# Causal mask of the self-attention stage shared between VectorE and TensorE, with a bf16 three-part mask table and a relocated scratch buffer

A Trainium2 kernel in raw Bass, reviewed for correctness before it was run.

## The reference

~~~python
import numpy as np
import jax
import jax.numpy as jnp
def _softmax(x, axis=-1):
    return jax.nn.softmax(x, axis=axis)
def _gelu(x):
    return jax.nn.gelu(x, approximate=True)
def _silu(x):
    return jax.nn.silu(x)
def _sigmoid(x):
    return jax.nn.sigmoid(x)
def _layernorm(x, axis=-1, eps=1e-05):
    m = jnp.mean(x, axis=axis, keepdims=True)
    v = jnp.var(x, axis=axis, keepdims=True)
    return (x - m) / jnp.sqrt(v + eps)
def _scatter_add(tgt, idx, src, axis=0):
    return tgt.at[idx].add(src)
def _segment_sum(src, seg, n):
    return jax.ops.segment_sum(src, seg, n)
kernel_name = 'mk_xattn_seq_d2_seqx_r4_b6f3cc'
def setup_inputs(seed: int=0):
    np.random.seed(seed)
    _w = jnp.asarray
    def _rec_inputs():
        import jax
        import jax.numpy as jnp
        _rk = jax.random.key(seed)
        x = 7.22e-05 + 1 * jax.random.normal(jax.random.fold_in(_rk, 1), (8, 512, 256), jnp.float32)
        _lenS = 512 - jax.random.randint(jax.random.fold_in(_rk, 7), (8,), 0, max(1, 512 // 4) + 1, jnp.int32)
        _lenS2 = 1601 - jax.random.randint(jax.random.fold_in(_rk, 8), (8,), 0, max(1, 1601 // 4) + 1, jnp.int32)
        _ctx_1024P = jax.random.normal(jax.random.fold_in(_rk, 11), (8, 16, 256), jnp.float32)
        _ctx_1024c = jax.random.dirichlet(jax.random.fold_in(_rk, 511), 0.3 * jnp.ones((16,), jnp.float32), (8, 1601))
        _ctx_1024t = jnp.einsum('bsk,bkd->bsd', _ctx_1024c, _ctx_1024P)
        _ctx_1024t = _ctx_1024t * jax.lax.rsqrt(jnp.mean(jnp.square(_ctx_1024t)) + 1e-12) * 0.953939
        ctx_1024 = 4.13588e-05 + 0.999923 * (_ctx_1024t + 0.3 * jax.random.normal(jax.random.fold_in(_rk, 611), (8, 1601, 256), jnp.float32))
        _validS = jnp.arange(512)[None, :] < _lenS[:, None]
        _validS2 = jnp.arange(1601)[None, :] < _lenS2[:, None]
        _causal = jnp.tril(jnp.ones((512, 512), dtype=bool))
        mask_SxS_fc0 = jnp.where(jnp.broadcast_to(_causal[:, :], (512, 512)), 0.0, -1000000000.0).astype(jnp.float32)
        return (x, ctx_1024, mask_SxS_fc0)
    x, ctx_1024, mask_SxS_fc0 = _rec_inputs()
    def _L0_xattn_setup():
        import jax, jax.numpy as jnp
        import numpy as np
        D_MODEL = 256
        NUM_HEADS = 16
        HEAD_DIM = D_MODEL // NUM_HEADS
        EPS = 1e-06
        def rmsnorm(x, w):
            xf = x.astype(jnp.float32)
            n = xf * jax.lax.rsqrt(jnp.mean(xf * xf, axis=-1, keepdims=True) + EPS)
            return (n * w.astype(jnp.float32)).astype(x.dtype)
        key = jax.random.key(seed)
        ks = jax.random.split(key, 8)
        B, S, K = (4, 512, 512)
        s = 1.0 / np.sqrt(D_MODEL)
        return {'x': jax.random.normal(ks[0], (B, S, D_MODEL), jnp.float32), 'kv': jax.random.normal(ks[1], (B, K, D_MODEL), jnp.float32), 'wq': jax.random.normal(ks[2], (D_MODEL, D_MODEL), jnp.float32) * s, 'wk': jax.random.normal(ks[3], (D_MODEL, D_MODEL), jnp.float32) * s, 'wv': jax.random.normal(ks[4], (D_MODEL, D_MODEL), jnp.float32) * s, 'wo': jax.random.normal(ks[5], (D_MODEL, D_MODEL), jnp.float32) * s, 'bo': jnp.zeros((D_MODEL,), jnp.float32), 'gq': jnp.ones((D_MODEL,), jnp.float32), 'gkv': jnp.ones((D_MODEL,), jnp.float32)}
    _L0_xattn_all = _L0_xattn_setup()
    _L0_xattn_in = {k: v for k, v in _L0_xattn_all.items() if k in ('wq', 'wk', 'wv', 'wo', 'bo', 'gq', 'gkv')}
    del _L0_xattn_all
    def _L1_xattn_setup():
        import jax, jax.numpy as jnp
        import numpy as np
        B, QL, KVL = (4, 256, 375)
        D, H, MLP = (256, 16, 1024)
        DH = D // H
        EPS = 1e-05
        NEG = -1000000000.0
        def layernorm(x, w, b):
            m = jnp.mean(x, axis=-1, keepdims=True)
            v = jnp.mean((x - m) ** 2, axis=-1, keepdims=True)
            return (x - m) / jnp.sqrt(v + EPS) * w + b
        def gelu_exact(x):
            return x * 0.5 * (1.0 + jax.lax.erf(x * np.float32(0.7071067811865476)))
        def mha(xq, xkv, qw, qb, kw, vw, vb, ow, ob, mask=None):
            nb, ql = (xq.shape[0], xq.shape[1])
            kl = xkv.shape[1]
            q = xq @ qw.T + qb
            k = xkv @ kw.T
            v = xkv @ vw.T + vb
            scale = np.float32(DH ** (-0.25))
            q = q.reshape(nb, ql, H, DH) * scale
            k = k.reshape(nb, kl, H, DH) * scale
            v = v.reshape(nb, kl, H, DH)
            logits = jnp.einsum('bqhd,bkhd->bhqk', q, k)
            if mask is not None:
                logits = logits + mask[:ql, :kl]
            p = jax.nn.softmax(logits, axis=-1)
            o = jnp.einsum('bhqk,bkhd->bqhd', p, v).reshape(nb, ql, H * DH)
            return o @ ow.T + ob
        key = jax.random.key(seed)
        ks = jax.random.split(key, 20)
        s = 0.02
        inp = {'x': jax.random.normal(ks[0], (B, QL, D), jnp.float32), 'xa': jax.random.normal(ks[1], (B, KVL, D), jnp.float32), 'mask': jnp.where(jnp.tril(jnp.ones((QL, QL), bool)), 0.0, NEG).astype(jnp.float32), 'attn_ln_w': jnp.ones((D,), jnp.float32), 'attn_ln_b': jnp.zeros((D,), jnp.float32), 'q_w': jax.random.normal(ks[2], (D, D), jnp.float32) * s, 'q_b': jnp.zeros((D,), jnp.float32), 'k_w': jax.random.normal(ks[3], (D, D), jnp.float32) * s, 'v_w': jax.random.normal(ks[4], (D, D), jnp.float32) * s, 'v_b': jnp.zeros((D,), jnp.float32), 'o_w': jax.random.normal(ks[5], (D, D), jnp.float32) * s, 'o_b': jnp.zeros((D,), jnp.float32), 'cross_ln_w': jnp.ones((D,), jnp.float32), 'cross_ln_b': jnp.zeros((D,), jnp.float32), 'cq_w': jax.random.normal(ks[6], (D, D), jnp.float32) * s, 'cq_b': jnp.zeros((D,), jnp.float32), 'ck_w': jax.random.normal(ks[7], (D, D), jnp.float32) * s, 'cv_w': jax.random.normal(ks[8], (D, D), jnp.float32) * s, 'cv_b': jnp.zeros((D,), jnp.float32), 'co_w': jax.random.normal(ks[9], (D, D), jnp.float32) * s, 'co_b': jnp.zeros((D,), jnp.float32), 'mlp_ln_w': jnp.ones((D,), jnp.float32), 'mlp_ln_b': jnp.zeros((D,), jnp.float32), 'fc1_w': jax.random.normal(ks[10], (MLP, D), jnp.float32) * s, 'fc1_b': jnp.zeros((MLP,), jnp.float32), 'fc2_w': jax.random.normal(ks[11], (D, MLP), jnp.float32) * s, 'fc2_b': jnp.zeros((D,), jnp.float32)}
        return inp
    _L1_xattn_all = _L1_xattn_setup()
    _L1_xattn_in = {k: v for k, v in _L1_xattn_all.items() if k in ('attn_ln_w', 'attn_ln_b', 'q_w', 'q_b', 'k_w', 'v_w', 'v_b', 'o_w', 'o_b', 'cross_ln_w', 'cross_ln_b', 'cq_w', 'cq_b', 'ck_w', 'cv_w', 'cv_b', 'co_w', 'co_b', 'mlp_ln_w', 'mlp_ln_b', 'fc1_w', 'fc1_b', 'fc2_w', 'fc2_b')}
    del _L1_xattn_all
    return {'x': x, 'ctx_1024': ctx_1024, 'mask_SxS_fc0': mask_SxS_fc0, 'L0_xattn_wq': _L0_xattn_in['wq'], 'L0_xattn_wk': _L0_xattn_in['wk'], 'L0_xattn_wv': _L0_xattn_in['wv'], 'L0_xattn_wo': _L0_xattn_in['wo'], 'L0_xattn_bo': _L0_xattn_in['bo'], 'L0_xattn_gq': _L0_xattn_in['gq'], 'L0_xattn_gkv': _L0_xattn_in['gkv'], 'L1_xattn_attn_ln_w': _L1_xattn_in['attn_ln_w'], 'L1_xattn_attn_ln_b': _L1_xattn_in['attn_ln_b'], 'L1_xattn_q_w': _L1_xattn_in['q_w'], 'L1_xattn_q_b': _L1_xattn_in['q_b'], 'L1_xattn_k_w': _L1_xattn_in['k_w'], 'L1_xattn_v_w': _L1_xattn_in['v_w'], 'L1_xattn_v_b': _L1_xattn_in['v_b'], 'L1_xattn_o_w': _L1_xattn_in['o_w'], 'L1_xattn_o_b': _L1_xattn_in['o_b'], 'L1_xattn_cross_ln_w': _L1_xattn_in['cross_ln_w'], 'L1_xattn_cross_ln_b': _L1_xattn_in['cross_ln_b'], 'L1_xattn_cq_w': _L1_xattn_in['cq_w'], 'L1_xattn_cq_b': _L1_xattn_in['cq_b'], 'L1_xattn_ck_w': _L1_xattn_in['ck_w'], 'L1_xattn_cv_w': _L1_xattn_in['cv_w'], 'L1_xattn_cv_b': _L1_xattn_in['cv_b'], 'L1_xattn_co_w': _L1_xattn_in['co_w'], 'L1_xattn_co_b': _L1_xattn_in['co_b'], 'L1_xattn_mlp_ln_w': _L1_xattn_in['mlp_ln_w'], 'L1_xattn_mlp_ln_b': _L1_xattn_in['mlp_ln_b'], 'L1_xattn_fc1_w': _L1_xattn_in['fc1_w'], 'L1_xattn_fc1_b': _L1_xattn_in['fc1_b'], 'L1_xattn_fc2_w': _L1_xattn_in['fc2_w'], 'L1_xattn_fc2_b': _L1_xattn_in['fc2_b']}
def reference(x, ctx_1024, mask_SxS_fc0, L0_xattn_wq, L0_xattn_wk, L0_xattn_wv, L0_xattn_wo, L0_xattn_bo, L0_xattn_gq, L0_xattn_gkv, L1_xattn_attn_ln_w, L1_xattn_attn_ln_b, L1_xattn_q_w, L1_xattn_q_b, L1_xattn_k_w, L1_xattn_v_w, L1_xattn_v_b, L1_xattn_o_w, L1_xattn_o_b, L1_xattn_cross_ln_w, L1_xattn_cross_ln_b, L1_xattn_cq_w, L1_xattn_cq_b, L1_xattn_ck_w, L1_xattn_cv_w, L1_xattn_cv_b, L1_xattn_co_w, L1_xattn_co_b, L1_xattn_mlp_ln_w, L1_xattn_mlp_ln_b, L1_xattn_fc1_w, L1_xattn_fc1_b, L1_xattn_fc2_w, L1_xattn_fc2_b):
    import jax
    import jax.numpy as jnp
    def _L0_xattn_ref(x, kv, wq, wk, wv, wo, bo, gq, gkv):
        import jax, jax.numpy as jnp
        import numpy as np
        D_MODEL = 256
        NUM_HEADS = 16
        HEAD_DIM = D_MODEL // NUM_HEADS
        EPS = 1e-06
        def rmsnorm(x, w):
            xf = x.astype(jnp.float32)
            n = xf * jax.lax.rsqrt(jnp.mean(xf * xf, axis=-1, keepdims=True) + EPS)
            return (n * w.astype(jnp.float32)).astype(x.dtype)
        B, S, _ = x.shape
        K = kv.shape[1]
        xn = rmsnorm(x, gq)
        kvn = rmsnorm(kv, gkv)
        q = (xn @ wq.T).reshape(B, S, NUM_HEADS, HEAD_DIM)
        k = (kvn @ wk.T).reshape(B, K, NUM_HEADS, HEAD_DIM)
        v = (kvn @ wv.T).reshape(B, K, NUM_HEADS, HEAD_DIM)
        scale = HEAD_DIM ** (-0.5)
        scores = jnp.einsum('bshd,bkhd->bhsk', q, k) * scale
        attn = jax.nn.softmax(scores, axis=-1)
        o = jnp.einsum('bhsk,bkhd->bshd', attn, v).reshape(B, S, D_MODEL)
        out = o @ wo.T + bo
        return xn + out
    def _L1_xattn_ref(x, xa, mask, attn_ln_w, attn_ln_b, q_w, q_b, k_w, v_w, v_b, o_w, o_b, cross_ln_w, cross_ln_b, cq_w, cq_b, ck_w, cv_w, cv_b, co_w, co_b, mlp_ln_w, mlp_ln_b, fc1_w, fc1_b, fc2_w, fc2_b):
        import jax, jax.numpy as jnp
        import numpy as np
        B, QL, KVL = (4, 256, 375)
        D, H, MLP = (256, 16, 1024)
        DH = D // H
        EPS = 1e-05
        NEG = -1000000000.0
        def layernorm(x, w, b):
            m = jnp.mean(x, axis=-1, keepdims=True)
            v = jnp.mean((x - m) ** 2, axis=-1, keepdims=True)
            return (x - m) / jnp.sqrt(v + EPS) * w + b
        def gelu_exact(x):
            return x * 0.5 * (1.0 + jax.lax.erf(x * np.float32(0.7071067811865476)))
        def mha(xq, xkv, qw, qb, kw, vw, vb, ow, ob, mask=None):
            nb, ql = (xq.shape[0], xq.shape[1])
            kl = xkv.shape[1]
            q = xq @ qw.T + qb
            k = xkv @ kw.T
            v = xkv @ vw.T + vb
            scale = np.float32(DH ** (-0.25))
            q = q.reshape(nb, ql, H, DH) * scale
            k = k.reshape(nb, kl, H, DH) * scale
            v = v.reshape(nb, kl, H, DH)
            logits = jnp.einsum('bqhd,bkhd->bhqk', q, k)
            if mask is not None:
                logits = logits + mask[:ql, :kl]
            p = jax.nn.softmax(logits, axis=-1)
            o = jnp.einsum('bhqk,bkhd->bqhd', p, v).reshape(nb, ql, H * DH)
            return o @ ow.T + ob
        h = layernorm(x, attn_ln_w, attn_ln_b)
        x = x + mha(h, h, q_w, q_b, k_w, v_w, v_b, o_w, o_b, mask=mask)
        h = layernorm(x, cross_ln_w, cross_ln_b)
        x = x + mha(h, xa, cq_w, cq_b, ck_w, cv_w, cv_b, co_w, co_b, mask=None)
        h = layernorm(x, mlp_ln_w, mlp_ln_b)
        h = gelu_exact(h @ fc1_w.T + fc1_b)
        x = x + (h @ fc2_w.T + fc2_b)
        return x
    x = _L0_xattn_ref(x, ctx_1024, L0_xattn_wq, L0_xattn_wk, L0_xattn_wv, L0_xattn_wo, L0_xattn_bo, L0_xattn_gq, L0_xattn_gkv)
    x = _L1_xattn_ref(x, ctx_1024, mask_SxS_fc0, L1_xattn_attn_ln_w, L1_xattn_attn_ln_b, L1_xattn_q_w, L1_xattn_q_b, L1_xattn_k_w, L1_xattn_v_w, L1_xattn_v_b, L1_xattn_o_w, L1_xattn_o_b, L1_xattn_cross_ln_w, L1_xattn_cross_ln_b, L1_xattn_cq_w, L1_xattn_cq_b, L1_xattn_ck_w, L1_xattn_cv_w, L1_xattn_cv_b, L1_xattn_co_w, L1_xattn_co_b, L1_xattn_mlp_ln_w, L1_xattn_mlp_ln_b, L1_xattn_fc1_w, L1_xattn_fc1_b, L1_xattn_fc2_w, L1_xattn_fc2_b)
    return x
_drawn_inputs = setup_inputs
def setup_inputs(seed=0):
    import zlib
    import numpy as np
    out = dict(_drawn_inputs(seed))
    spreads = {'L0_xattn_bo': (0.0, 0.1),
     'L0_xattn_gq': (1.0, 0.2),
     'L0_xattn_gkv': (1.0, 0.2),
     'L1_xattn_attn_ln_w': (1.0, 0.6),
     'L1_xattn_attn_ln_b': (0.0, 0.8),
     'L1_xattn_q_b': (0.0, 0.8),
     'L1_xattn_v_b': (0.0, 0.315),
     'L1_xattn_o_b': (0.0, 0.1),
     'L1_xattn_cross_ln_w': (1.0, 0.6),
     'L1_xattn_cross_ln_b': (0.0, 0.8),
     'L1_xattn_cq_b': (0.0, 0.8),
     'L1_xattn_cv_b': (0.0, 0.317),
     'L1_xattn_co_b': (0.0, 0.1),
     'L1_xattn_mlp_ln_w': (1.0, 0.6),
     'L1_xattn_mlp_ln_b': (0.0, 0.8),
     'L1_xattn_fc1_b': (0.0, 0.1),
     'L1_xattn_fc2_b': (0.0, 0.1)}
    factors = {'mask_SxS_fc0': 6.84,
     'L1_xattn_q_w': 8.0,
     'L1_xattn_k_w': 8.0,
     'L1_xattn_cq_w': 8.0,
     'L1_xattn_ck_w': 8.0}
    for name, (base, spread) in spreads.items():
        noise = np.random.default_rng([zlib.crc32(name.encode()), seed]).standard_normal(out[name].shape)
        drawn = base * np.exp(spread * noise) if base else spread * noise
        out[name] = jnp.asarray(drawn.astype(out[name].dtype))
    for name, factor in factors.items():
        out[name] = (out[name] * factor).astype(out[name].dtype)
    return out
~~~

## The kernel before

This version passed the check below.

Parts that the change does not touch are left out, as marked.

~~~python
from contextlib import ExitStack
import concourse.bass as bass
import concourse.mybir as mybir
P = 128
B, S, D = 8, 512, 256
H, DH = 16, 16
KV = 1601
F = 1024
GH = 4
NG = H // GH
GW = GH * DH
VH = DH + 1
DC = D // P
FC = F // P
NQT = S // P
KVT = -(-KV // P)
SCALE = DH ** -0.5
EPS_RMS, EPS_LN = 1e-6, 1e-5
K_PARTS = [0, 0, 0, 1, 1, 2]
Q_PARTS = [0, 1, 2, 0, 1, 0]
PR = DH * len(K_PARTS)
MR = 3
MAX_ROWS = GH * (S // P)
SB = 3
MB = 3
NP = 2
NCP = 4
FLAT = GH * NG * KV
ROW_NAMES = ["L0_xattn_gq", "L0_xattn_bo", "L1_xattn_v_b", "L1_xattn_o_b",
             "L1_xattn_cv_b", "L1_xattn_co_b", "L1_xattn_fc2_b"]
COL_NAMES = ["L0_xattn_gq", "L0_xattn_gkv", "L1_xattn_attn_ln_w", "L1_xattn_attn_ln_b",
             "L1_xattn_cross_ln_w", "L1_xattn_cross_ln_b", "L1_xattn_mlp_ln_w", "L1_xattn_mlp_ln_b",
             "L1_xattn_q_b", "L1_xattn_cq_b", "L1_xattn_fc1_b"]
LOWEST = -3.4028234e38
BF16_ONES = 1.0019379
F32 = mybir.dt.float32
BF16 = mybir.dt.bfloat16
ALU = mybir.AluOpType
ACT = mybir.ActivationFunctionType
AX = mybir.AxisListType
class Count:
    def __init__(self, sems, unit=1, start=1):
        self.sems, self.unit = sems, unit
        self.base, self.per = {}, {}
        self.total = [start] * len(sems)
    def plan(self, stage, uses, times=B):
        n = len(self.sems)
        self.base[stage] = list(self.total)
# ... lines 49 to 59 left out
class Stage:
    def __init__(self, name, index, keys, masked):
        self.name, self.index, self.keys, self.masked = name, index, keys, masked
        self.KT = -(-keys // P)
# ... lines 64 to 73 left out
STAGES = (L0, SELF, CROSS)
# ... lines 75 to 128 left out
def build(nc, a, out):
    ctx = ExitStack()
    with ctx:
        def sb(name, shape, dt=F32):
            return ctx.enter_context(nc.sbuf_tensor(name, shape, dt))
        counts = []
        def sems(name, n=1, unit=1):
            counts.append(Count([ctx.enter_context(nc.semaphore(f"{name}{i}" if n > 1 else name)) for i in range(n)], unit))
            return counts[-1]
        def sem(name):
            return ctx.enter_context(nc.semaphore(name))
        def dram(name, shape, dt=F32):
            return nc.dram_tensor(name, shape, dt).ap()
# ... lines 142 to 147 left out
        keys = keys_flat[:, :].rearrange("p (g j t) -> p g j t", g=NG, j=GH)
        queries = sb("queries", [P, NG, GH, S], BF16)
        values = sb("values", [P, NG, KVT, GH, VH])
        probs = sb("probs", [P, NP, GH * S])
        v_stage = sb("v_stage", [P, NG, KVT, GH, VH])
        w_names = ["L0_xattn_wq", "L0_xattn_wk", "L0_xattn_wv", "L0_xattn_wo",
                   "L1_xattn_q_w", "L1_xattn_k_w", "L1_xattn_v_w", "L1_xattn_o_w",
                   "L1_xattn_cq_w", "L1_xattn_ck_w", "L1_xattn_cv_w", "L1_xattn_co_w"]
        weights = sb("weights", [P, len(w_names), DC, D])
        w = {n: weights[:, i] for i, n in enumerate(w_names)}
        mask_q = sb("mask_q", [P, NQT, S])
        mask_k = sb("mask_k", [P, S // P, S])
        x_res = sb("x_res", [P, NQT, D])
        x_new = sb("x_new", [P, NQT, D])
        x_hat = sb("x_hat", [P, NQT, D])
        hT = sb("hT", [P, DC, S])
        o_tok = sb("o_tok", [P, NQT, D])
        oT = sb("oT", [P, DC, S])
        o_sum = sb("o_sum", [P, S])
        proj = sb("proj", [P, 2, S])
        parts = sb("parts", [P, 2, 3, S], BF16)
        rows = sb("rows", [P, len(ROW_NAMES), D])
        row = {n: rows[:, i] for i, n in enumerate(ROW_NAMES)}
        cols = sb("cols", [P, len(COL_NAMES), DC])
        col = {n: cols[:, i] for i, n in enumerate(COL_NAMES[:-1])}
        fc1_b = sb("fc1_b", [P, FC])
        q_bias = sb("q_bias", [P, 2, DC])
        ident = sb("ident", [P, P])
        ident_b = sb("ident_b", [P, P], BF16)
        neg_half = sb("neg_half", [P, KVT + NQT])
        NTT = KVT + NQT
        stats = sb("stats", [P, NTT, 6])
        mean_var = sb("mean_var", [P, NTT, 2])
        spread = sb("spread", [P, 2, NTT])
        rstd = sb("rstd", [P, NTT])
        part_max = sb("part_max", [P, GH * NQT * 4])
        neg_max = sb("neg_max", [P, GH * NQT])
        max_parts = sb("max_parts", [P, MR * GH * NQT], BF16)
        max_rows = sb("max_rows", [MR * GH * NQT, P], BF16)
        junk = sb("junk", [P, MB, S], BF16)
        recip = sb("recip", [P, NQT, GH])
        f32_flat = keys_flat[:, :].bitcast(F32)
        c_tok = f32_flat[:, 0:KVT * D].rearrange("p (t d) -> p t d", t=KVT)
        at = KVT * D
        c_raw = f32_flat[:, at:at + DC * KV].rearrange("p (c t) -> p c t", c=DC)
        at += DC * KV
        c_norm = f32_flat[:, at:at + DC * KV].rearrange("p (c t) -> p c t", c=DC)
        c_proj = probs[:, 0].rearrange("p (i t) -> p i t", i=NCP)
        c_parts = queries[:, 0:3].rearrange("p a g t -> p (a g t)").rearrange("p (i k t) -> p i k t", i=NCP, k=3)
        fc1 = mask_q[:, :, :].rearrange("p t k -> p (t k)").rearrange("p (c f) -> p c f", c=DC)
        fc2 = mask_k[:, :, :].rearrange("p t q -> p (t q)").rearrange("p (c d) -> p c d", c=FC)
        h1 = f32_flat[:, 0:FC * S].rearrange("p (c t) -> p c t", c=FC)
        psum = ctx.enter_context(nc.psum_tensor("psum", [P, 8, 512], F32))
        s_ps = psum[:, 0:SB]
        m_ps = psum[:, SB:SB + MB]
        o_ps = psum[:, 6]
        small = psum[:, 7]
        def tok(dr, b):
            return dr[bass.ds(b, 1)].rearrange("b (t p) d -> p (b t) d", p=P)
        def staged(t, r=P):
            return v_stage[0:r, :, t, :, 0:DH]
        def by_head(ap):
            return ap.rearrange("p (g j d) -> p g j d", g=NG, j=GH)
        constants = sem("constants_loaded")
        late_constants = sem("late_constants_loaded")
        ctx_loaded = sems("ctx_tokens_loaded", unit=16)
        raw_loaded = sems("ctx_raw_loaded", unit=16)
        xin_loaded = sems("x_loaded", unit=16)
        ident_made = sem("ident_made")
        bias_made = sem("bias_made")
        consts_set = sem("consts_set")
        norm_step = sems("norm_step")
        rstd_made = sems("rstd_made")
        hat_made = sems("hat_made")
        big_full = sems("bank_full", 8)
        turned = sems("turned")
        proj_made = sems("proj_made", 2)
        rest_step = sems("rest_step", 2)
        rest_made = sems("rest_made", 2)
        parts_made = sems("parts_made", 2)
        parts_stored = sems("parts_stored", 2, 16)
        v_made = sems("v_made")
# ... lines 230 to 237 left out
        N_LOADS = len(K_PARTS) + len(Q_PARTS) + 1
# ... lines 239 to 302 left out
        A = "context"
# ... lines 304 to 319 left out
        with nc.Block() as block:
# ... lines 321 to 413 left out
            def _(dve):
# ... lines 415 to 419 left out
                def norm_statistics(b):
# ... lines 421 to 433 left out
                    nc.vector.scalar_tensor_tensor(out=spread[:, 1, :], in0=spread[:, 0, :], scalar=EPS_RMS, in1=mean_var[:, :, 1],
                                                   op0=ALU.add, op1=ALU.add).then_inc(norm_step.sem(0), 1)
                def norm_apply(b):
                    dve.wait_ge(*rstd_made.done(A, b, 0))
                    dve.wait_ge(*xn_made.before(A, b, 0))
                    dve.wait_ge(*turned.before(A, b, 0))
                    for t, src, r in tiles:
                        dst = src if t < KVT else x_hat[:, t - KVT, :]
                        nc.vector.tensor_scalar(dst, src, rstd[0:r, t:t + 1], None, ALU.mult).then_inc(hat_made.sem(0), 1)
                def body(b, last_batch):
                    u = 0
                    for k, (kind, n, what) in enumerate(plan):
                        if kind in ("key", "query"):
                            cw = splits[u][2][1]
                            f, p = c_proj[:, u % NCP, 0:cw], c_parts[:, u % NCP, :, 0:cw]
                            dve.wait_ge(*c_proj_made.done(A, b, u))
                            nc.vector.tensor_tensor(f, f, p[:, 0, :], ALU.subtract).then_inc(c_rest_step.sem(u), 1)
                            dve.wait_ge(*c_rest_step.done(A, b, u))
                            nc.vector.tensor_copy(p[:, 1, :], f).then_inc(c_rest_made.sem(u), 1)
# ... lines 453 to 472 left out
                                last.then_inc(v_made.sem(0), 1)
                norm_statistics(0)
                norm_apply(0)
                dve.wait_ge(constants, 16 * n_const)
                dve.wait_ge(consts_set, 2)
                with dve.Fori(0, B - 1) as b:
                    body(b, False)
                body(B - 1, True)
                dve.wait_ge(late_constants, 16 * n_late)
                for i, n in enumerate(("L1_xattn_q_b", "L1_xattn_cq_b")):
                    nc.vector.tensor_scalar(q_bias[:, i, :], col[n], SCALE, None, ALU.mult).then_inc(bias_made, 1)
                dve.wait_ge(bias_made, 4)
            @block.scalar
            def _(act):
                act.wait_ge(constants, 16 * n_const)
                with act.Fori(0, B) as b:
                    u = 0
                    for k, (kind, n, what) in enumerate(plan):
                        bank = psum[:, k % 8]
                        if kind in ("turn", "xturn"):
                            act.wait_ge(*big_full.done(A, b, k))
                        if kind == "turn":
                            t0, t1 = what[0] * P, min(what[-1] * P + P, KV)
                            nc.scalar.activation(c_norm[:, n, t0:t1], bank[:, 0:t1 - t0], ACT.Copy,
                                                 scale=col["L0_xattn_gkv"][:, n:n + 1]).then_inc(turned.sem(0), 1)
# ... lines 498 to 500 left out
                        if kind in ("key", "query"):
                            cw = splits[u][2][1]
                            act.wait_ge(*big_full.done(A, b, k))
                            act.wait_ge(*c_parts_stored.before(A, b, u))
                            scale = SCALE if kind == "query" else 1.0
                            nc.scalar.activation(c_proj[:, u % NCP, 0:cw], bank[:, 0:cw], ACT.Copy, scale=scale)
                            nc.scalar.activation(c_parts[:, u % NCP, 0, 0:cw], bank[:, 0:cw], ACT.Copy, scale=scale).then_inc(c_proj_made.sem(u), 1)
                            u += 1
            @block.tensor
            def _(pe):
                pe.wait_ge(constants, 16 * n_const)
                pe.wait_ge(ident_made, 4)
                def body(b, before):
                    for k, (kind, n, what) in enumerate(plan):
                        bank = psum[:, k % 8]
                        if k < 8 and before is not None:
                            signal, use = reader[max(range(k, len(plan), 8))]
                            pe.wait_ge(*signal.done(A, before, use))
                        if k >= 8:
                            signal, use = reader[k - 8]
                            pe.wait_ge(*signal.done(A, b, use))
                        if kind == "turn":
                            pe.wait_ge(*hat_made.done(A, b, what[-1]))
# ... lines 524 to 546 left out
                        if kind == "value":
                            for i, t in enumerate(what):
                                r = L0.rows[t]
                                for c in range(DC):
                                    last = nc.tensor.matmul(bank[0:r, i * D:(i + 1) * D], kv_jobs[n][3][:, c, t * P:t * P + r],
                                                            kv_jobs[n][2][:, c, :], start=c == 0, stop=c == DC - 1)
                        last.then_inc(big_full.sem(k), 1)
                body(0, None)
                with pe.Fori(0, B - 1) as before:
                    body(before + 1, before)
        n_split = {"L0": 4, "self": 2, "cross": 0}
        for st in STAGES:
            for c, uses in ((group_loaded, NG), (max_rows_loaded, NG), (s_full, GH * st.steps), (masked_done, GH * st.steps * st.masked),
                            (exp_done, GH * st.steps), (pv_done, st.steps), (m_full, NG * st.max_uses),
                            (m_free, NG * st.max_uses), (max_step, NG), (max_first, NG), (max_rest, NG), (max_second, NG), (max_ready, NG),
                            (o_moved, NG), (recip_made, NG),
                            (res_loaded, 1), (res_made, 1), (x_stored, 1), (t_step, 3), (t_rstd, 1), (t_hat, NQT),
                            (h_stored, st is CROSS), (proj_made, n_split[st.name]), (rest_step, n_split[st.name]),
                            (rest_made, n_split[st.name]), (parts_made, n_split[st.name]), (parts_stored, n_split[st.name]),
                            (v_stored, st is L0)):
                c.plan(st.name, int(uses))
        for c in (small_full, small_free):
            c.plan("start", 1, 1)
            for st in STAGES:
                for kind, times in (("first", 1), ("mid", B - 2), ("last", 1)):
# ... lines 572 to 585 left out
        def bodies(eng, body):
# ... lines 587 to 591 left out
            body(Body(CROSS, "end"))
        def steps(body):
            return range(1 if body.kind == "end" else body.st.steps)
        with nc.Block() as block:
            @block.sync
            def _(sp):
                def load_group(st, b, k):
# ... lines 599 to 603 left out
                    for i, (kp, qp) in enumerate(zip(K_PARTS, Q_PARTS)):
                        r0, r1 = i * DH, (i + 1) * DH
                        sp.dma_start(queries[r0:r1, g, :, :], heads(q_dram[st.index], qp)).then_inc(loaded, 16)
                        sp.dma_start(keys[r0:r1, g, :, 0:st.keys], heads(k_dram[st.index], kp)).then_inc(loaded, 16)
                    src = v_dram[st.index][bass.ds(b, 1), g].rearrange("b p e -> (b p) e")
                    sp.dma_start(values[:, g, 0:st.KT].rearrange("p t j e -> p (t j e)"), src).then_inc(loaded, 16)
                def load_max_rows(g, moved):
                    sp.wait_ge(*moved)
                    for i in range(MR):
# ... lines 613 to 615 left out
                        s = max_rows[i * n:(i + 1) * n, :]
                        sp.dma_start(dst, s).then_inc(max_rows_loaded.sem(g), 16)
                def stores_done(st, b, all_of_b):
                    at = Count.done if all_of_b else Count.before
                    sp.wait_ge(*at(x_stored, st.name, b, 0))
                    for u in range(len(tail_splits(st)))[-2:]:
                        sp.wait_ge(*(parts_stored.done(st.name, b, u) if all_of_b else parts_stored.before(st.name, b, u % 2)))
                    if st is L0:
                        sp.wait_ge(*at(v_stored, st.name, b, 0))
# ... lines 625 to 649 left out
                def body(bd):
# ... lines 651 to 656 left out
                    for i in steps(bd):
                        g, t = divmod(i, KT)
                        to = bd.following(g + 3) if bd.kind != "end" else None
                        if t == 1 and to:
                            if g:
                                sp.wait_ge(*pv_done.done(st.name, bd.b, g * KT - 1))
                            elif bd.kind == "first" and bd.tail_st is not None:
                                sp.wait_ge(*pv_done.done(bd.tail_st.name, B - 1, bd.tail_st.steps - 1))
                            else:
                                sp.wait_ge(*pv_done.before(st.name, bd.b, (st.steps - 1) % NP))
                            if to[0] is not st and g == 1:
                                stores_done(st, B - 2, False)
# ... lines 669 to 683 left out
            def _(pool):
                for g in range(NG):
                    words = keys_flat[PR:PR + MR, g * GH * KV:(g + 1) * GH * KV].bitcast(F32)
                    nc.gpsimd.memset(words, BF16_ONES).then_inc(ones_set, 1)
                pool.wait_ge(ones_set, NG)
                def body(bd):
                    st, b = bd.tail_st, bd.tail_b
# ... lines 691 to 693 left out
                    nc.gpsimd.tensor_tensor(x_res[:, :, :], x_res[:, :, :], out_b[st.name].unsqueeze(1).broadcast_to([P, NQT, D]),
                                            ALU.add).then_inc(res_made.sem(0), 1)
                    pool.wait_ge(*t_step.done(st.name, b, 2))
                    nc.gpsimd.tensor_tensor(rstd[:, 0:NQT], spread[:, 0, 0:NQT], neg_half[:, 0:NQT], ALU.pow).then_inc(t_rstd.sem(0), 1)
                    for u in range(len(tail_splits(st))):
                        pool.wait_ge(*rest_made.done(st.name, b, u))
                        nc.gpsimd.tensor_tensor(parts[:, u % 2, 2, :], proj[:, u % 2, :], parts[:, u % 2, 1, :],
                                                ALU.subtract).then_inc(parts_made.sem(u), 1)
                bodies(pool, body)
            @block.tensor
            def _(pe):
                def group_maxima(to, some):
# ... lines 706 to 709 left out
                    if some[0] == 0:
                        pe.wait_ge(*group_loaded.done(st.name, b, k))
                    for n in some:
                        r, c = divmod(n, st.NCH)
                        j, qt = divmod(r, NQT)
                        c0, cw = st.chunks[c]
                        use = k * st.max_uses + n
                        pe.wait_ge(*m_free.before(st.name, b, use))
                        nc.tensor.matmul(m_ps[:, use % MB, 0:cw], queries[0:PR, g, j, qt * P:(qt + 1) * P],
                                         keys[0:PR, g, j, c0:c0 + cw], start=True, stop=True).then_inc(m_full.sem(use), 1)
                def turn_maxima(to, before):
                    pe.wait_ge(*before)
                    pe.wait_ge(*max_ready.done(to[0].name, to[1], to[2]))
                    nc.tensor.matmul(small[0:MR * MAX_ROWS, 0:P], max_parts[:, :], ident_b[:, :],
                                     start=True, stop=True).then_inc(small_full.sem(0), 1)
                def scores(st, b, i, heads):
                    g, t = divmod(i, st.KT)
                    r = st.rows[t]
                    if t == 0 and heads[0] == 0:
                        pe.wait_ge(*max_rows_loaded.done(st.name, b, g))
                    for j in heads:
                        use = GH * i + j
                        pe.wait_ge(*exp_done.before(st.name, b, use))
                        nc.tensor.matmul(s_ps[0:r, use % SB, :], keys[0:PR + MR, g, j, t * P:t * P + r],
                                         queries[0:PR + MR, g, j, :], start=True, stop=True).then_inc(s_full.sem(use), 1)
                def weighted_sums(st, b, i):
                    g, t = divmod(i, st.KT)
                    r = st.rows[t]
                    for j in range(GH):
                        pe.wait_ge(*exp_done.done(st.name, b, GH * i + j))
                    if t == 0:
                        pe.wait_ge(*o_moved.before(st.name, b, g))
                    for j in range(GH):
                        last = nc.tensor.matmul(o_ps[32 * j:32 * j + VH, :], values[0:r, g, t, j, :],
                                                probs[0:r, i % NP, j * S:(j + 1) * S], start=t == 0, stop=t == st.KT - 1,
                                                tile_position=(0, 32 * j), skip_group_check=True)
                    last.then_inc(pv_done.sem(i), 1)
                def turn_sums(bd, item, st, b, g):
                    pe.wait_ge(*small_at(small_free, bd, item, False))
                    pe.wait_ge(*o_moved.done(st.name, b, g))
                    for t in range(NQT):
                        mm = nc.tensor.transpose(small[:, t * P:(t + 1) * P], o_sum[:, t * P:(t + 1) * P], ident[:, :])
                    mm.then_inc(small_full.sem(0), 1)
                def tail(bd, what):
                    st, b = bd.tail_st, bd.tail_b
# ... lines 755 to 757 left out
                    c = int(what[-1])
                    pe.wait_ge(*small_at(small_free, bd, ("tail", what), False))
                    if what[:2] == "oT":
                        for t in range(NQT):
# ... lines 762 to 771 left out
                    if what[:3] == "out" or what[0] == "v":
                        src, wt = (oT, out_w[st.name]) if what[0] == "o" else (hT, v_w)
                        for i in range(2):
                            t = 2 * c + i
                            for n in range(DC):
                                mm = nc.tensor.matmul(small[:, i * D:(i + 1) * D], src[:, n, t * P:(t + 1) * P], wt[:, n, :],
                                                      start=n == 0, stop=n == DC - 1)
                    mm.then_inc(small_full.sem(0), 1)
                first = (L0, 0, 0)
                group_maxima(first, range(L0.max_uses))
                turn_maxima(first, small_free.before("start", 0, 0))
                pe.wait_ge(ones_set, NG)
                def body(bd):
                    for i in steps(bd):
# ... lines 786 to 801 left out
                                turn_sums(bd, (kind, item), bd.st, bd.b, item)
                            if kind == "max":
                                turn_maxima(bd.following(item), small_at(small_free, bd, (kind, item), False))
                bodies(pe, body)
            @block.scalar
            def _(act):
                def exps(st, b, i, heads):
                    r = st.rows[i % st.KT]
                    if heads[0] == 0:
                        act.wait_ge(*pv_done.before(st.name, b, i))
                    for j in heads:
                        use = GH * i + j
                        act.wait_ge(*(masked_done if st.masked else s_full).done(st.name, b, use))
                        nc.scalar.activation(probs[0:r, i % NP, j * S:(j + 1) * S], s_ps[0:r, use % SB, :],
                                             ACT.Exp).then_inc(exp_done.sem(use), 1)
                def move_sums(bd, st, b, g, turned_before):
                    act.wait_ge(*pv_done.done(st.name, b, (g + 1) * st.KT - 1))
                    if turned_before:
                        act.wait_ge(*turned_before)
                    nc.scalar.activation(o_sum[:, :], o_ps[:, :], ACT.Copy).then_inc(o_moved.sem(0), 1)
                def tail(bd, what):
                    st, b = bd.tail_st, bd.tail_b
                    if what[:2] not in ("oT", "hT") and what[0] not in "qk":
                        return
                    c = int(what[-1])
                    act.wait_ge(*small_at(small_full, bd, ("tail", what), True))
                    if what[:2] == "oT":
                        mv = nc.scalar.activation(oT[:, c, :], small[:, :], ACT.Copy)
                    if what[:2] == "hT":
                        if st is CROSS and c == 0:
                            act.wait_ge(*h_stored.before(st.name, b, 0))
                        mv = nc.scalar.activation(hT[:, c, :], small[:, :], ACT.Identity, bias=ln_b[st.name][:, c:c + 1],
                                                  scale=ln_w[st.name][:, c:c + 1])
                    if what[0] in "qk":
                        u = tail_splits(st).index(what)
                        act.wait_ge(*parts_stored.before(st.name, b, u))
                        for dst in (proj[:, u % 2, :], parts[:, u % 2, 0, :]):
                            if what[0] == "q":
# ... lines 840 to 864 left out
            @block.vector
            def _(dve):
                def group_maxima(to, some):
                    for n in some:
                        st, b, k = to
                        r, c = divmod(n, st.NCH)
                        c0, cw = st.chunks[c]
                        use = k * st.max_uses + n
                        dve.wait_ge(*m_full.done(st.name, b, use))
                        dst = part_max[:, n:n + 1]
                        if st.masked:
                            settle(dve, "dve")
                            op = nc.vector.tensor_tensor_reduce(junk[:, use % MB, 0:cw], m_ps[:, use % MB, 0:cw],
                                                                mask_q[:, r % NQT, c0:c0 + cw], 1.0, LOWEST, ALU.add, ALU.max, dst)
                        else:
                            op = nc.vector.tensor_reduce(dst, m_ps[:, use % MB, 0:cw], AX.X, ALU.max)
                        op.then_inc(m_free.sem(use), 1)
                def split_maxima(to):
                    st, b, k = to
                    end = (k + 1) * st.max_uses
                    for use in range(end - MB, end):
                        dve.wait_ge(*m_free.done(st.name, b, use))
                    n = MAX_ROWS
                    nc.vector.tensor_reduce(neg_max[:, :], part_max[:, 0:st.max_uses].rearrange("p (r c) -> p r c", c=st.NCH),
                                            AX.X, ALU.max, negate=True).then_inc(max_step.sem(0), 1)
                    dve.wait_ge(*max_step.done(st.name, b, k))
                    nc.vector.tensor_copy(max_parts[:, 0:n], neg_max[:, :]).then_inc(max_first.sem(0), 1)
                    dve.wait_ge(*max_first.done(st.name, b, k))
                    nc.vector.tensor_tensor(neg_max[:, :], neg_max[:, :], max_parts[:, 0:n], ALU.subtract).then_inc(max_rest.sem(0), 1)
                    dve.wait_ge(*max_rest.done(st.name, b, k))
                    nc.vector.tensor_copy(max_parts[:, n:2 * n], neg_max[:, :]).then_inc(max_second.sem(0), 1)
                    dve.wait_ge(*max_second.done(st.name, b, k))
                    nc.vector.tensor_tensor(max_parts[:, 2 * n:3 * n], neg_max[:, :], max_parts[:, n:2 * n],
                                            ALU.subtract).then_inc(max_ready.sem(0), 1)
                def move_maxima(full):
                    dve.wait_ge(*full)
                    nc.vector.tensor_copy(max_rows[:, :], small[0:MR * MAX_ROWS, 0:P]).then_inc(small_free.sem(0), 1)
                def add_mask(st, b, i, heads):
                    for j in heads:
                        use = GH * i + j
                        dve.wait_ge(*s_full.done(st.name, b, use))
                        nc.vector.tensor_tensor(s_ps[:, use % SB], s_ps[:, use % SB], mask_k[:, i % st.KT, :],
                                                ALU.add).then_inc(masked_done.sem(use), 1)
                def normalize(bd, item, st, b, g):
                    dve.wait_ge(*small_at(small_full, bd, item, True))
                    v = small[:, :].rearrange("p (t j r) -> p t j r", t=NQT, j=GH)
                    nc.vector.reciprocal(recip[:, :, :], v[:, :, :, DH]).then_inc(recip_made.sem(0), 1)
                    dve.wait_ge(*recip_made.done(st.name, b, g))
                    dst = o_tok[:, :, g * GW:(g + 1) * GW].rearrange("p t (j d) -> p t j d", j=GH)
                    nc.vector.tensor_tensor(dst, v[:, :, :, 0:DH], recip[:, :, :].unsqueeze(3).broadcast_to([P, NQT, GH, DH]),
                                            ALU.mult).then_inc(small_free.sem(0), 1)
                def norm_statistics(bd):
                    st, b = bd.tail_st, bd.tail_b
                    dve.wait_ge(*small_at(small_free, bd, ("tail", "out1"), True))
                    for t in range(NQT):
                        op = nc.vector.bn_stats(stats[:, t, :], x_new[:, t, :])
# ... lines 921 to 926 left out
                    dve.wait_ge(*t_step.done(st.name, b, 1))
                    nc.vector.tensor_scalar(spread[:, 0, 0:NQT], mean_var[:, 0:NQT, 1], EPS_LN, None, ALU.add).then_inc(t_step.sem(0), 1)
                def norm_apply(bd):
                    st, b = bd.tail_st, bd.tail_b
                    dve.wait_ge(*t_rstd.done(st.name, b, 0))
                    for t in range(NQT):
                        nc.vector.tensor_scalar(x_hat[:, t, :], x_new[:, t, :], mean_var[:, t, 0:1], rstd[:, t:t + 1],
                                                ALU.subtract, ALU.mult).then_inc(t_hat.sem(0), 1)
                def tail(bd, what):
                    st, b = bd.tail_st, bd.tail_b
                    if what == "turn3":
                        normalize(bd, ("tail", what), st, b, NG - 1)
                    if what[:3] == "out":
                        t = 2 * int(what[-1])
                        if t == 0:
                            dve.wait_ge(*res_made.done(st.name, b, 0))
                            dve.wait_ge(*x_stored.before(st.name, b, 0))
                        dve.wait_ge(*small_at(small_full, bd, ("tail", what), True))
                        nc.vector.tensor_tensor(x_new[:, t:t + 2, :], small[:, :].rearrange("p (t d) -> p t d", t=2), x_res[:, t:t + 2, :],
                                                ALU.add).then_inc(small_free.sem(0), 1)
                        if t:
                            norm_statistics(bd)
                            if bd.kind == "end":
                                norm_apply(bd)
                    if what[0] in "qk":
                        u = tail_splits(st).index(what)
                        f, p = proj[:, u % 2, :], parts[:, u % 2]
                        dve.wait_ge(*small_at(small_free, bd, ("tail", what), True))
                        nc.vector.tensor_tensor(f, f, p[:, 0, :], ALU.subtract).then_inc(rest_step.sem(u), 1)
                        dve.wait_ge(*rest_step.done(st.name, b, u))
                        nc.vector.tensor_copy(p[:, 1, :], f).then_inc(rest_made.sem(u), 1)
                    if what[0] == "v":
                        t = 2 * int(what[-1])
                        if t == 0:
                            dve.wait_ge(*v_stored.before(st.name, b, 0))
                        dve.wait_ge(*small_at(small_full, bd, ("tail", what), True))
                        for i in range(2):
                            op = nc.vector.tensor_tensor(staged(t + i), by_head(small[:, i * D:(i + 1) * D]),
# ... lines 965 to 970 left out
                def body(bd):
                    def use_small(items):
                        for kind, item in items:
                            if kind == "tail":
                                tail(bd, item)
                            if kind == "turn":
                                normalize(bd, (kind, item), bd.st, bd.b, item)
                            if kind == "max":
                                move_maxima(small_at(small_full, bd, (kind, item), True))
                    for i in steps(bd):
                        to, some = bd.share(i)
                        third = -(-len(some) // 3)
                        if bd.st.masked and bd.kind != "end":
                            add_mask(bd.st, bd.b, i, (0, 1))
                        group_maxima(to, some[:third])
                        if bd.st.masked and bd.kind != "end":
                            add_mask(bd.st, bd.b, i, (2, 3))
                        if i:
                            use_small(bd.small[i - 1][-1:])
                        if bd.kind != "end" and bd.tail_st is not None and i == bd.step_of(("tail", "out1")) + 2:
                            norm_apply(bd)
                        group_maxima(to, some[third:])
                        if some and some[-1] == to[0].max_uses - 1:
                            split_maxima(to)
                        use_small(bd.small[i][:-1])
                    use_small(bd.small[i][-1:])
                bodies(dve, body)
        M = "mlp"
        N_F = FC + NQT // 2
# ... lines 1000 to 1002 left out
        with nc.Block() as block:
# ... lines 1004 to 1025 left out
            def _(pool):
                with pool.Fori(0, B) as b:
                    pool.wait_ge(*res_loaded.done(M, b, 0))
                    nc.gpsimd.tensor_tensor(x_res[:, :, :], x_res[:, :, :], row["L1_xattn_fc2_b"].unsqueeze(1).broadcast_to([P, NQT, D]),
                                            ALU.add).then_inc(res_made.sem(0), 1)
            @block.tensor
            def _(pe):
# ... lines 1033 to 1050 left out
            @block.scalar
            def _(act):
                with act.Fori(0, B) as b:
                    for m in range(FC):
                        act.wait_ge(*f_full.done(M, b, m))
                        nc.scalar.activation(h1[:, m, :], psum[:, m], ACT.Gelu, bias=fc1_b[:, m:m + 1]).then_inc(gelu_done.sem(0), 1)
            @block.vector
# ... lines 1058 to 1065 left out
_TURNED = [n for n in (
    "L0_xattn_wq", "L0_xattn_wk", "L0_xattn_wv", "L0_xattn_wo", "L1_xattn_q_w", "L1_xattn_k_w", "L1_xattn_v_w",
    "L1_xattn_o_w", "L1_xattn_cq_w", "L1_xattn_ck_w", "L1_xattn_cv_w", "L1_xattn_co_w", "L1_xattn_fc1_w", "L1_xattn_fc2_w")]
def kernel(**inputs):
# ... lines 1070 to 1089 left out
    for name, value in laid.items():
        arrays[f"in_{name}"] = value
        a[name] = nc.dram_tensor(f"in_{name}", value.shape, mybir.dt.from_np(value.dtype), kind="ExternalInput").ap()
    out = nc.dram_tensor("out_x", (B, S, D), F32, kind="ExternalOutput").ap()
# ... lines 1094 to 1097 left out
~~~

## The change

VectorE added the mask to every head's scores in PSUM. The change leaves heads 0 and 1 there and lets TensorE add the mask for heads 2 and 3 by accumulating an identity matmul over three bf16 parts of the mask into the score bank. The parts are split once, at the end of the context block, with half of `probs` as workspace. To make room in SBUF, the throwaway output of the masked row maxima moves into tiles of `v_stage` that the attention block does not use.

~~~diff
--- before.py
+++ after.py
@@ -23,16 +23,18 @@
 MAX_ROWS = GH * (S // P)
 SB = 3
 MB = 3
 NP = 2
+MASK_DVE = 2
 NCP = 4
 FLAT = GH * NG * KV
 ROW_NAMES = ["L0_xattn_gq", "L0_xattn_bo", "L1_xattn_v_b", "L1_xattn_o_b",
              "L1_xattn_cv_b", "L1_xattn_co_b", "L1_xattn_fc2_b"]
 COL_NAMES = ["L0_xattn_gq", "L0_xattn_gkv", "L1_xattn_attn_ln_w", "L1_xattn_attn_ln_b",
              "L1_xattn_cross_ln_w", "L1_xattn_cross_ln_b", "L1_xattn_mlp_ln_w", "L1_xattn_mlp_ln_b",
              "L1_xattn_q_b", "L1_xattn_cq_b", "L1_xattn_fc1_b"]
 LOWEST = -3.4028234e38
+MASK_FLOOR = -3.0e38
 BF16_ONES = 1.0019379
 F32 = mybir.dt.float32
 BF16 = mybir.dt.bfloat16
 ALU = mybir.AluOpType
@@ -156,8 +158,9 @@
         weights = sb("weights", [P, len(w_names), DC, D])
         w = {n: weights[:, i] for i, n in enumerate(w_names)}
         mask_q = sb("mask_q", [P, NQT, S])
         mask_k = sb("mask_k", [P, S // P, S])
+        mask_parts = sb("mask_parts", [P, 3, S // P, S], BF16)
         x_res = sb("x_res", [P, NQT, D])
         x_new = sb("x_new", [P, NQT, D])
         x_hat = sb("x_hat", [P, NQT, D])
         hT = sb("hT", [P, DC, S])
@@ -183,9 +186,8 @@
         part_max = sb("part_max", [P, GH * NQT * 4])
         neg_max = sb("neg_max", [P, GH * NQT])
         max_parts = sb("max_parts", [P, MR * GH * NQT], BF16)
         max_rows = sb("max_rows", [MR * GH * NQT, P], BF16)
-        junk = sb("junk", [P, MB, S], BF16)
         recip = sb("recip", [P, NQT, GH])
         f32_flat = keys_flat[:, :].bitcast(F32)
         c_tok = f32_flat[:, 0:KVT * D].rearrange("p (t d) -> p t d", t=KVT)
         at = KVT * D
@@ -193,8 +195,9 @@
         at += DC * KV
         c_norm = f32_flat[:, at:at + DC * KV].rearrange("p (c t) -> p c t", c=DC)
         c_proj = probs[:, 0].rearrange("p (i t) -> p i t", i=NCP)
         c_parts = queries[:, 0:3].rearrange("p a g t -> p (a g t)").rearrange("p (i k t) -> p i k t", i=NCP, k=3)
+        junk = [v_stage[:, i, NQT:KVT].rearrange("p t j e -> p (t j e)")[:, 0:S // 2].bitcast(BF16) for i in range(MB)]
         fc1 = mask_q[:, :, :].rearrange("p t k -> p (t k)").rearrange("p (c f) -> p c f", c=DC)
         fc2 = mask_k[:, :, :].rearrange("p t q -> p (t q)").rearrange("p (c d) -> p c d", c=FC)
         h1 = f32_flat[:, 0:FC * S].rearrange("p (c t) -> p c t", c=FC)
         psum = ctx.enter_context(nc.psum_tensor("psum", [P, 8, 512], F32))
@@ -213,8 +216,9 @@
         ctx_loaded = sems("ctx_tokens_loaded", unit=16)
         raw_loaded = sems("ctx_raw_loaded", unit=16)
         xin_loaded = sems("x_loaded", unit=16)
         ident_made = sem("ident_made")
+        mask_step = sem("mask_split_step")
         bias_made = sem("bias_made")
         consts_set = sem("consts_set")
         norm_step = sems("norm_step")
         rstd_made = sems("rstd_made")
@@ -481,8 +485,16 @@
                 dve.wait_ge(late_constants, 16 * n_late)
                 for i, n in enumerate(("L1_xattn_q_b", "L1_xattn_cq_b")):
                     nc.vector.tensor_scalar(q_bias[:, i, :], col[n], SCALE, None, ALU.mult).then_inc(bias_made, 1)
                 dve.wait_ge(bias_made, 4)
+                rest = probs[:, 1].rearrange("p (t q) -> p t q", t=S // P)
+                nc.vector.tensor_scalar(rest, mask_k[:, :, :], MASK_FLOOR, None, ALU.max).then_inc(mask_step, 1)
+                for k in range(3):
+                    dve.wait_ge(mask_step, 2 * k + 1)
+                    nc.vector.tensor_copy(mask_parts[:, k], rest).then_inc(mask_step, 1)
+                    dve.wait_ge(mask_step, 2 * k + 2)
+                    if k < 2:
+                        nc.vector.tensor_tensor(rest, rest, mask_parts[:, k], ALU.subtract).then_inc(mask_step, 1)
             @block.scalar
             def _(act):
                 act.wait_ge(constants, 16 * n_const)
                 with act.Fori(0, B) as b:
@@ -555,9 +567,9 @@
                 with pe.Fori(0, B - 1) as before:
                     body(before + 1, before)
         n_split = {"L0": 4, "self": 2, "cross": 0}
         for st in STAGES:
-            for c, uses in ((group_loaded, NG), (max_rows_loaded, NG), (s_full, GH * st.steps), (masked_done, GH * st.steps * st.masked),
+            for c, uses in ((group_loaded, NG), (max_rows_loaded, NG), (s_full, GH * st.steps), (masked_done, MASK_DVE * st.steps * st.masked),
                             (exp_done, GH * st.steps), (pv_done, st.steps), (m_full, NG * st.max_uses),
                             (m_free, NG * st.max_uses), (max_step, NG), (max_first, NG), (max_rest, NG), (max_second, NG), (max_ready, NG),
                             (o_moved, NG), (recip_made, NG),
                             (res_loaded, 1), (res_made, 1), (x_stored, 1), (t_step, 3), (t_rstd, 1), (t_hat, NQT),
@@ -729,10 +741,16 @@
                         pe.wait_ge(*max_rows_loaded.done(st.name, b, g))
                     for j in heads:
                         use = GH * i + j
                         pe.wait_ge(*exp_done.before(st.name, b, use))
-                        nc.tensor.matmul(s_ps[0:r, use % SB, :], keys[0:PR + MR, g, j, t * P:t * P + r],
-                                         queries[0:PR + MR, g, j, :], start=True, stop=True).then_inc(s_full.sem(use), 1)
+                        with_mask = st.masked and j >= MASK_DVE
+                        mm = nc.tensor.matmul(s_ps[0:r, use % SB, :], keys[0:PR + MR, g, j, t * P:t * P + r],
+                                              queries[0:PR + MR, g, j, :], start=True, stop=not with_mask)
+                        if with_mask:
+                            for k in range(3):
+                                mm = nc.tensor.matmul(s_ps[:, use % SB, :], ident_b[:, :], mask_parts[:, k, t, :],
+                                                      start=False, stop=k == 2)
+                        mm.then_inc(s_full.sem(use), 1)
                 def weighted_sums(st, b, i):
                     g, t = divmod(i, st.KT)
                     r = st.rows[t]
                     for j in range(GH):
@@ -810,9 +828,12 @@
                     if heads[0] == 0:
                         act.wait_ge(*pv_done.before(st.name, b, i))
                     for j in heads:
                         use = GH * i + j
-                        act.wait_ge(*(masked_done if st.masked else s_full).done(st.name, b, use))
+                        if st.masked and j < MASK_DVE:
+                            act.wait_ge(*masked_done.done(st.name, b, MASK_DVE * i + j))
+                        else:
+                            act.wait_ge(*s_full.done(st.name, b, use))
                         nc.scalar.activation(probs[0:r, i % NP, j * S:(j + 1) * S], s_ps[0:r, use % SB, :],
                                              ACT.Exp).then_inc(exp_done.sem(use), 1)
                 def move_sums(bd, st, b, g, turned_before):
                     act.wait_ge(*pv_done.done(st.name, b, (g + 1) * st.KT - 1))
@@ -873,9 +894,9 @@
                         dve.wait_ge(*m_full.done(st.name, b, use))
                         dst = part_max[:, n:n + 1]
                         if st.masked:
                             settle(dve, "dve")
-                            op = nc.vector.tensor_tensor_reduce(junk[:, use % MB, 0:cw], m_ps[:, use % MB, 0:cw],
+                            op = nc.vector.tensor_tensor_reduce(junk[use % MB][:, 0:cw], m_ps[:, use % MB, 0:cw],
                                                                 mask_q[:, r % NQT, c0:c0 + cw], 1.0, LOWEST, ALU.add, ALU.max, dst)
                         else:
                             op = nc.vector.tensor_reduce(dst, m_ps[:, use % MB, 0:cw], AX.X, ALU.max)
                         op.then_inc(m_free.sem(use), 1)
@@ -903,9 +924,9 @@
                     for j in heads:
                         use = GH * i + j
                         dve.wait_ge(*s_full.done(st.name, b, use))
                         nc.vector.tensor_tensor(s_ps[:, use % SB], s_ps[:, use % SB], mask_k[:, i % st.KT, :],
-                                                ALU.add).then_inc(masked_done.sem(use), 1)
+                                                ALU.add).then_inc(masked_done.sem(MASK_DVE * i + j), 1)
                 def normalize(bd, item, st, b, g):
                     dve.wait_ge(*small_at(small_full, bd, item, True))
                     v = small[:, :].rearrange("p (t j r) -> p t j r", t=NQT, j=GH)
                     nc.vector.reciprocal(recip[:, :, :], v[:, :, :, DH]).then_inc(recip_made.sem(0), 1)
@@ -980,12 +1001,10 @@
                     for i in steps(bd):
                         to, some = bd.share(i)
                         third = -(-len(some) // 3)
                         if bd.st.masked and bd.kind != "end":
-                            add_mask(bd.st, bd.b, i, (0, 1))
+                            add_mask(bd.st, bd.b, i, range(MASK_DVE))
                         group_maxima(to, some[:third])
-                        if bd.st.masked and bd.kind != "end":
-                            add_mask(bd.st, bd.b, i, (2, 3))
                         if i:
                             use_small(bd.small[i - 1][-1:])
                         if bd.kind != "end" and bd.tail_st is not None and i == bd.step_of(("tail", "out1")) + 2:
                             norm_apply(bd)
~~~

## The check

The check is the build for the chip, then a run in the instruction-level simulator with its race detector on. The run must end, and the outputs must be finite and agree with the reference within bounds. The ways it can end:

A. it passes
B. a data race: two accesses to the same memory (SBUF, PSUM or DRAM) that nothing orders, a PSUM bank conflict among them
C. a semaphore race: a wait that different increments can meet, or an increment or clear that is not ordered with a wait and can change what the wait sees
D. deadlock or hang: instructions wait on each other for ever, whether the build finds the cycle, the simulator stops, or the run times out
E. NaN or inf turns up in an output or on the way
F. wrong values: finite, but they differ from the reference by more than the check allows
G. a read of memory that was never written or still holds another tile's data, or an access out of bounds
H. the build refuses the kernel: no space, an operand or instruction that the hardware rules do not allow, or a check of the builder such as low-precision accumulation
I. the chip stops the program with an error

## The review, before the run

**SBUF space.** `mask_parts` takes 3·4·512·2 = 12288 bytes per partition, and dropping `junk` returns 3072. Summing the visible allocations, with `keys_flat` taken as bf16 (51232 bytes), gives about 212024 bytes. The Trainium skill's SBUF page leaves about 208 KiB usable, which is 212992. Padding every tensor to 32 bytes adds about 160, so it fits with under 1 KiB spare. A hidden tensor or coarser padding would break it.

**`junk` inside `v_stage`.** Each piece is `v_stage[:, i, NQT:KVT]`: 9·68 = 612 floats, of which 256 become 512 bf16. That covers the self stage's single 512-wide chunk. The three pieces lie in different groups.
- The attention block writes `v_stage` only through `staged(t + i)`, tiles 0 to 3.
- The self-stage V store should read 0:4, since the load side takes `values[:, g, 0:st.KT]` with KT = 4. The store line is not shown.
- The context block's stores of tiles 4 and up must finish before the attention loads. VectorE reaches the first masked maxima only after waits that descend from those loads.
- Clobbering the ones column in tiles 4 and up is harmless, because they are staged only in the context block.
- Reuse of one piece is ordered by `m_free`, then PE's `m_free.before`, then `m_full`.

**Mask split.** `mask_step` goes 1; 2, 3; 4, 5; 6. The waits are 1, 2, 3, 4, 5, 6, so every dependent pair is ordered and the last copy is awaited before the block ends. `rest` is `probs[:, 1]`, while `c_proj` uses only `probs[:, 0]`. `mask_k` should be covered by `constants` or `late_constants`, both awaited by this point. All of `mask_parts` is written.

**Accumulation group.** The score matmul starts with `stop=not with_mask`; three matmuls with `start=False` follow in the same bank, and the last stops. Rows are 128 for every self tile, so both output slices match. No other matmul enters that bank between them. The increment sits on the last matmul. The PSUM page's rule, that a starting matmul resets the bank's bits and later ones add, gives the intended sum.

**`s_full` and `masked_done`.** The plan is now `MASK_DVE * st.steps` = 32. VectorE increments `masked_done.sem(MASK_DVE * i + j)` and ScalarE waits on the same index for j < 2. The old count, 64 over three banks, already divided unevenly, so 32 needs nothing new if the counter rotates over three. Heads 2 and 3 wait on `s_full`. PE cannot pass a bank's use before its exp, because of `exp_done.before`.

**Ordering formerly carried by removed waits.** VectorE no longer waits on `s_full` for heads 2 and 3.
- `max_parts`, `max_rows`, `o_tok` and `x_new` have their own chains through `small_full`, `small_free`, `max_ready` or `x_stored`.
- PE still takes `max_ready`, `m_free` and `small_free` explicitly.
- ScalarE's writes to `proj` and `parts` wait on `parts_stored`.

**Deadlock.** The change removes VectorE work from the score chain and adds no wait to PE, so no new cycle arises unless a hidden wait uses the old `masked_done` index.

**Numerics.** The mask is 0 or -6.84e9, far from `MASK_FLOOR`. Three bf16 parts carry it to about fp32 precision, and zeros stay exact. Identity zeros times finite values give no NaN. Masked scores underflow to zero in exp, as before. Both operands of the mask matmul are bf16.

**Build details.** The bitcast from fp32 to bf16 goes to a narrower type, unlike the earlier ones, but over a contiguous, 4-byte-aligned run. The new DVE operations repeat operand forms already used.

Least trust: the `v_stage` overlay, which depends on hidden store lines, and the thin SBUF margin.

A 0.84, B 0.05, C 0.01, D 0.02, E 0.01, F 0.02, G 0.01, H 0.04, I 0.00

Forecast: A

## The result

The version passed the check.

## Which parts matter

Each of these was run through the same check:

- the change without its part at lines 485 to 559 (from `@block.scalar`) of the kernel before: read memory that it had not written, or went out of bounds ("RuntimeError: Attempt to read data for sbuf tensor mask_parts (id: 14) accessed memory that's uninitialized")
- the change without its part at lines 733 to 814 (from `nc.tensor.matmul(s_ps[0:r, use % SB, :], keys[0:PR + MR, g, j, t * P:t`) of the kernel before: deadlocked ("DeadlockException: Deadlock detected! / simulate(): machine quiescent with 22 timeline(s) still parked — deadlock: /   core 0 I-16695: parked on SemWait { wait: SyncWait { sync_type: semaphore, id: 168, ant_name: Some("masked1"), wait_mode: sem_ge_imm, wait_value: Some(3), wait_reg: None }, receive_overhead_ns: 8 }")

## Why

The run passed, so the question is what holds the riskiest places together.

**The index of the mask handshake.** VectorE increments `masked_done.sem(MASK_DVE * i + j)` for heads 0 and 1. ScalarE waits with `masked_done.done(st.name, b, MASK_DVE * i + j)` for the same heads, and on `s_full` for heads 2 and 3. The plan counts `MASK_DVE * st.steps`, which is 2·16 = 32 per batch.

The run without lines 733 to 814 restores both the old `scores` and the old ScalarE wait, and it deadlocked with a timeline parked on `masked1` at value 3. Suppose three semaphores that start at 1; the line that makes them is left out, but the message agrees with this.
- The old wait for use 4 (step 1, head 0) then asks semaphore 1 for value 3.
- VectorE's second increment of semaphore 1 is index 4, at step 2, head 0, which is use 8.
- PE's score for use 8 needs bank 8 mod 3 = 2, so `exp_done.before` makes it wait for the exp of use 5.
- In ScalarE's order, use 4 stands before use 5. ScalarE is the waiter. The increment it needs lies behind an exp that it has not reached.

The same run drops the mask matmuls too. The parked semaphore points to the wait, but no run reverts the wait alone.

**The table is written before it is read.** `mask_parts` has one writer, `nc.vector.tensor_copy(mask_parts[:, k], rest)`. The run without lines 485 to 559, which also restores the old plan of `GH * st.steps`, stopped on an uninitialised read of `mask_parts`, so PE does read it and nothing else fills it. `mask_step` rises 1 to 6, each dependent step waits for the one before it, and the wait for 6 completes the last copy before VectorE leaves the block. Dropping one of the waits for 2 to 5 would leave a copy and a subtract on `rest` unordered (not run).

**Accumulation.** The score matmul has `start=True, stop=not with_mask`. The three mask matmuls have `start=False` and write the same bank `use % SB`. A `start=True` on one of them would overwrite the scores (not run). `mm.then_inc(s_full.sem(use), 1)` follows the loop, so the signal sits on the last matmul. On the first matmul it would let ScalarE read the bank while PE still adds the mask (not run).

**Orientation.** `ident_b` as stationary operand reproduces `mask_parts[:, k, t, :]` row for row. This is the layout that VectorE adds for heads 0 and 1, `mask_k[:, i % st.KT, :]`.

**Numerics.** The mask is 0 or -6.84e9. Zeros split exactly, and a masked score underflows in `ACT.Exp`. `MASK_FLOOR` would matter only for a mask near the fp32 limit or infinite, where a bf16 part could become infinite and an identity zero times infinity gives NaN. These inputs do not exercise it.

**`junk` and space.** Tiles `NQT:KVT` of `v_stage` give 612 floats per group, of which 256 are used. The visible attention-stage writes go to `staged(t + i)`, tiles 0 to 3. Reuse goes through `m_free` and `m_full`. The build accepted the allocation, and the race detector reported nothing.

**Not settled.** No run isolates the new `masked_done` plan, the `junk` overlay or the flags. The stores of `v_stage`, the `Count` methods and PE's step order are left out. That the overlay stays clear of the stores rests on the pass and the visible indices.

## On a chip

No chip run is shown. The Trainium skill's PSUM page says that two engines on one bank and quadrant at the same time raise an error and can corrupt data; the code keeps PE, VectorE and ScalarE apart on each score bank by `s_full`, `masked_done` and `exp_done`. Whether the new split of work is faster on the chip is shown by nothing here.

## The review in hindsight

The forecast was right. The step that carried it was the check that VectorE's increment and ScalarE's wait use the same index `MASK_DVE * i + j`, with the plan shrunk to 32. The deadlock paragraph named the weak spot, no new cycle "unless a hidden wait uses the old `masked_done` index". The run with the old `scores` and the old wait parked on a `masked1` semaphore, in line with that.

The semaphore values of the mask split were also traced one by one. Its claim that all of `mask_parts` is written agrees with the pass, in which no read of unwritten memory was reported; the run without the split shows that nothing else fills the table.

The review gave its least trust to the `v_stage` overlay and the SBUF margin. Neither failed. No run with a part left out tests the overlay, so its safety is supported by the pass and not isolated.

## What to carry to other kernels

When a handshake covers fewer uses than before, renumber the planned count, the increments and the waits together. A wait left on the old numbering can ask for an increment that lies behind the waiter's own later work. When an operand moves to a precomputed table, check that all of it is written before the first reader, and that a wait or a barrier orders the two. When one matmul becomes an accumulation group, put the completion increment on the last matmul, let only the first start the group, and check that the first writes every partition that the later ones write.
